# A change to a kernel

A Trainium2 kernel in raw Bass. Each change is traced through the code before it is run; then its result is given, and at the end why.

## The inputs

From the reference program:

~~~python
kernel_name = 'mk_prb_d1_jaxref_r4_a749c7'
~~~

The reference program's inputs, by name, type and shape:

~~~text
L0_attn_x: float32 [8, 512, 256]
L0_attn_Wq: float32 [256, 1024]
L0_attn_Wk: float32 [256, 1024]
L0_attn_Wv: float32 [256, 1024]
L0_attn_proj: float32 [64, 64]
L0_attn_Wo: float32 [1024, 256]
L0_attn_bo: float32 [256]
L0_ffn_g1: float32 [256]
L0_ffn_g2: float32 [256]
L0_ffn_wq: float32 [256, 256]
L0_ffn_wk: float32 [256, 64]
L0_ffn_wv: float32 [256, 64]
L0_ffn_wo: float32 [256, 256]
L0_ffn_gate: float32 [256, 4]
L0_ffn_w1: float32 [4, 256, 768]
L0_ffn_w2: float32 [4, 768, 256]
L0_ffn_w3: float32 [4, 256, 768]
~~~

## The kernel

This version passes the check below. Parts that the changes do not touch are left out, as marked.

~~~python
from contextlib import ExitStack
import concourse.bass as bass
from concourse import mybir
F32 = mybir.dt.float32
F32R = mybir.dt.float32r
BF16 = mybir.dt.bfloat16
ALU = mybir.AluOpType
ACT = mybir.ActivationFunctionType
AX = mybir.AxisListType.X
P = 128
B, S, D = 8, 512, 256
NJ = S // P
KT = D // P
LN_EPS = 1e-5
RMS_EPS = 1.1920928955078125e-07
LIN_EPS = 1e-6
NH, NKV, HD = 16, 4, 16
NU = NH // 2
NQ = NH // 4
PARTS_Q = ((0, 0), (16, 1), (48, 0))
PARTS_K = ((0, 0), (16, 0), (48, 1))
SHIFT_ROW = 32
P_OFF = (0, 512, 1024, 896)
# ... lines 24 to 30 stand in the diff
    def __init__(self, sem, per):
        self.sem, self.per, self.b, self.k = sem, per, 0, 0
    def start(self, b):
        self.b, self.k = b, 0
    def link(self, eng, ins):
        self.k += 1
        assert self.k <= self.per, "more steps than counted"
        ins.then_inc(self.sem, 1)
        eng.wait_ge(self.sem, self.b * self.per + self.k)
    def end(self):
        assert self.k == self.per, (self.k, self.per)
def first(b):
    return isinstance(b, int) and b == 0
def mm3(nc, out, lh, ll, rh, rl, start, stop):
    nc.tensor.matmul(out, lh, rh, start=start, stop=False)
    nc.tensor.matmul(out, lh, rl, start=False, stop=False)
    return nc.tensor.matmul(out, ll, rh, start=False, stop=stop)
def softmax_attention(nc, x, g1, wq, wk, wv, wo, ident_d, mask_d, cos_d, sin_d, qk_d, y2_d):
    x_v = x.rearrange("b (j p) d -> b p j d", p=P)
    y2_v = y2_d.rearrange("b (j p) d -> b p j d", p=P)
    qk_v = qk_d.rearrange("h (T p) t -> p T h t", p=P)
    with ExitStack() as ctx:
        def sb(name, shape, dt=F32):
            return ctx.enter_context(nc.sbuf_tensor(name, shape, dt))
        def sem(name):
            return ctx.enter_context(nc.semaphore(name))
        ident = sb("ident", [P, P])
# ... lines 58 to 60 left out
        cos = sb("cos", [P, S])
        sin = sb("sin", [P, S])
        g1c = sb("g1c", [P, KT])
        WQ, WK, WV = 2 * D, 4 * 64, NKV * HD
        wA = [sb(f"wA{i}", [P, KT, WQ + WK + WV], F32R) for i in range(2)]
        wO = [sb(f"wO{i}", [P, KT, D], F32R) for i in range(2)]
        zrow = sb("zrow", [2, 1, S])
        x_sb = sb("x_sb", [P, NJ, D])
# ... lines 69 to 74 left out
        mhalf = sb("mhalf", [P, 2 * NJ])
        xr = sb("xr", [P, NJ, D])
        xrT = [sb(f"xrT{i}", [P, KT, S], F32R) for i in range(2)]
        rc = sb("rc", [P, 3, S])
        rs = sb("rs", [P, 3, S])
# ... lines 80 to 89 left out
        oT = sb("oT", [P, 2, S])
# ... lines 91 to 94 left out
        ps = ctx.enter_context(nc.psum_tensor("ps", [P, 8, 512], F32))
        FRONT, MAXB, EXPB, PVB, TAILB = 0, 1, 4, 6, 7
        consts_loaded = sem("consts_loaded")
        weights_loaded = sem("weights_loaded")
        pool_prep = Steps(sem("pool_prep_step"), 1)
        dve_prep = Steps(sem("dve_prep_step"), 3)
        weights_ready = sem("weights_ready")
        zeros_ready = sem("zeros_ready")
        mask_turned = sem("mask_turned")
        x_loaded = sem("x_loaded")
# ... lines 105 to 107 left out
        ln_steps = Steps(sem("ln_step"), 6)
# ... lines 109 to 112 left out
        parts_steps = Steps(sem("parts_step"), 6)
# ... lines 114 to 125 left out
        ot_psum = sem("ot_psum")
        ot_recip = sem("ot_recip")
        ot_evac = sem("ot_evac")
# ... lines 129 to 184 left out
        def load_stacks(sp, f, e, par, half):
# ... lines 186 to 189 left out
            elif first(f):
                sp.wait_ge(zeros_ready, 1)
            if half == 0:
                sp.wait_ge(parts_stored, 16 * 3 * (f + 1))
            sp.dma_start(q[SHIFT_ROW:SHIFT_ROW + 65:64, us, :],
                         zrow[:].broadcast_to([2, NU // 2, S])).then_inc(stacked[half], 16)
            for a in range(2):
                for r, h in PARTS_Q:
                    src = qk_d[h, 0:NH * HD, :].rearrange("(u a c) t -> a c u t", a=2, c=HD)
                    sp.dma_start(q[64 * a + r:64 * a + r + HD, us, :], src[a][:, us, :]).then_inc(stacked[half], 16)
                for r, h in PARTS_K:
                    src = qk_d[h, NH * HD:(NH + NKV) * HD, :].rearrange("(g c) t -> c g t", c=HD)
                    sp.dma_start(k[64 * a + r:64 * a + r + HD, a, gs, :], src[:, gs, :]).then_inc(stacked[half], 16)
        def pe_part(pe, f, m, e, t, par):
            for what, n, k in order(f, m, e, t):
                if what == "front":
                    bank = ps[:, FRONT, :]
# ... lines 207 to 252 left out
                elif what == "exp":
# ... lines 254 to 258 left out
                    at = 0
# ... lines 260 to 333 left out
        def dve_part(dve, f, m, e, t, par):
# ... lines 335 to 339 left out
            for what, n, k in order(f, m, e, t):
                bank = ps[:, FRONT, :]
# ... lines 342 to 356 left out
                elif what == "rows":
# ... lines 358 to 360 left out
                    for j in range(NJ):
                        nc.vector.tensor_scalar(xr[:, j, :], x_sb[:, j, :], mv[:, j, 0:1], sc[:, j:j + 1],
                                                ALU.subtract, ALU.mult).then_inc(xr_ready, 1)
                elif what == "front":
                    if n < KT:
                        dve.wait_ge(front_hi, KT * f + n + 1)
                        nc.vector.tensor_tensor(xrT[1][:, n, :], bank, xrT[0][:, n, :].bitcast(F32),
                                                ALU.subtract).then_inc(front_evac, 1)
                    elif n < 8:
# ... lines 370 to 373 left out
                        nc.vector.tensor_tensor((rs if rot else rc)[:, T, :], bank, (sin if rot else cos)[:],
                                                ALU.mult).then_inc(front_evac, 1)
# ... lines 376 to 379 left out
                elif what == "max":
# ... lines 381 to 384 left out
                    src = ps[:, MAXB + i % 3, 0:w * len(heads)].rearrange("p (a k) -> p a k", k=w)
                    if len(heads) == 2:
                        dst = negm[:, j, n:n + NU + 1:NU]
                    else:
                        dst = negm[:, j, heads[0] * NU + n:heads[0] * NU + n + 1]
                    nc.vector.tensor_reduce(dst, src, AX, ALU.max, negate=True).then_inc(max_evac, 1)
# ... lines 391 to 395 left out
                elif what == "ot":
                    dve.wait_ge(ot_psum, NQ * e + n + 1)
                    o = ps[:, TAILB, :].rearrange("p (j s c) -> p j s c", j=NJ, s=4)
                    nc.vector.reciprocal(rsum[:], o[:, :, :, HD]).then_inc(ot_recip, 1)
                    dve.wait_ge(ot_recip, NQ * e + n + 1)
                    nc.vector.tensor_tensor(on2[:, :, n * 64:(n + 1) * 64].rearrange("p j (s c) -> p j s c", s=4),
                                            o[:, :, :, 0:HD], rsum[:].unsqueeze(3).broadcast_to([P, NJ, 4, HD]),
                                            ALU.mult).then_inc(ot_evac, 1)
                elif what == "tail":
                    if n < KT:
                        dve.wait_ge(tail_hi, KT * t + n + 1)
                        nc.vector.tensor_tensor(o2T[1][:, n, :], ps[:, TAILB, :], o2T[0][:, n, :].bitcast(F32),
                                                ALU.subtract).then_inc(tail_evac, 1)
# ... lines 409 to 415 left out
        def pool_part(pool, f, m, e, t, par):
            if f is None:
                return
            if not first(f):
                pool.wait_ge(xr_ready, NJ * f)
            pool.dma_start(x_sb[:], x_v[f]).then_inc(x_loaded, 16)
            pool.wait_ge(stats_ready, f + 1)
            nc.gpsimd.tensor_tensor(inv[:].rearrange("p a j -> p (a j)"), vin[:].rearrange("p a j -> p (a j)"),
                                    mhalf[:], ALU.pow).then_inc(roots_ready, 1)
            parts_steps.start(f)
            for T in range(3):
                pool.wait_ge(front_evac, NF * f + 2 * T + 4)
                if T == 0 and not first(f):
                    pool.wait_ge(parts_stored, 16 * 3 * f)
                parts_steps.link(pool, nc.gpsimd.tensor_tensor(qk[:, 0, T, :], rc[:, T, :], rs[:, T, :], ALU.add))
                parts_steps.link(pool, nc.gpsimd.tensor_tensor(rc[:, T, :], rc[:, T, :], rs[:, T, :], ALU.add))
                nc.gpsimd.tensor_tensor(qk[:, 1, T, :], rc[:, T, :], qk[:, 0, T, :].bitcast(F32),
                                        ALU.subtract).then_inc(parts_ready, 1)
            parts_steps.end()
# ... lines 435 to 448 left out
        def _(sp):
            sp.dma_start(ident[:], ident_d).then_inc(consts_loaded, 16)
# ... lines 451 to 455 left out
            sp.dma_start(raw[:, :, D:D + WV], wk.rearrange("(k p) n -> p k n", p=P)).then_inc(weights_loaded, 16)
            sp.dma_start(raw[:, :, D + WV:D + 2 * WV], wv.rearrange("(k p) n -> p k n", p=P)).then_inc(weights_loaded, 16)
            sp.dma_start(on2[:, 0:KT, :], wo.rearrange("(k p) n -> p k n", p=P)).then_inc(weights_loaded, 16)
            program(sp, sync_part)
            sp.wait_ge(y2_stored, 16 * B)
        @block.tensor
        def _(pe):
            pe.wait_ge(consts_loaded, 16 * 5)
            nc.tensor.transpose(ps[:, TAILB, 0:P], mask, ident[:]).then_inc(mask_turned, 1)
            pe.wait_ge(weights_ready, 2)
            pe.wait_ge(zeros_ready, 1)
# ... lines 467 to 471 left out
        def _(pool):
# ... lines 473 to 481 left out
            last.then_inc(zeros_ready, 1)
            program(pool, pool_part)
        @block.vector
        def _(dve):
# ... lines 486 to 499 left out
            for kt in range(KT):
# ... lines 501 to 504 left out
                for src, at, n in ((qv, D, D), (kv, WQ + P, WV), (kv, WQ + P + WV, WV)):
                    dst = hi[:, kt, at:at + n].rearrange("p (h c) -> p h c", c=HD)
                    nc.vector.tensor_scalar(dst[:, :, 0:8], src[:, :, 8:16], -1.0, None, ALU.mult)
                    nc.vector.tensor_copy(dst[:, :, 8:16], src[:, :, 0:8])
                for at in (WQ, WQ + WV):
                    nc.vector.tensor_copy(hi[:, kt, at:at + WV], raw[:, kt, D:D + WV])
            dve_prep.link(dve, nc.vector.tensor_copy(wO[0][:], on2[:, 0:KT, :]))
            for kt in range(KT):
                h32 = hi[:, kt, :].bitcast(F32)
                qv = raw[:, kt, 0:D].rearrange("p (h c) -> p h c", c=HD)
                kv = raw[:, kt, D:D + WV].rearrange("p (h c) -> p h c", c=HD)
                for src, at, n in ((raw[:, kt, 0:D], 0, D), (raw[:, kt, D:D + WV], WQ, WV),
                                   (raw[:, kt, D:D + WV], WQ + WV, WV), (raw[:, kt, D + WV:D + 2 * WV], WQ + WK, WV)):
                    nc.vector.tensor_tensor(lo[:, kt, at:at + n], src, h32[:, at:at + n], ALU.subtract)
                for src, at, n in ((qv, D, D), (kv, WQ + P, WV), (kv, WQ + P + WV, WV)):
                    dst = lo[:, kt, at:at + n].rearrange("p (h c) -> p h c", c=HD)
                    h = h32[:, at:at + n].rearrange("p (h c) -> p h c", c=HD)
                    nc.vector.scalar_tensor_tensor(out=dst[:, :, 0:8], in0=src[:, :, 8:16], scalar=-1.0, in1=h[:, :, 0:8],
                                                   op0=ALU.mult, op1=ALU.subtract)
                    nc.vector.tensor_tensor(dst[:, :, 8:16], src[:, :, 0:8], h[:, :, 8:16], ALU.subtract)
            dve_prep.link(dve, nc.vector.tensor_tensor(wO[1][:], on2[:, 0:KT, :], wO[0][:].bitcast(F32), ALU.subtract))
            dve.wait_ge(zeros_ready, 1)
# ... lines 527 to 532 left out
def linear_attention(nc, x, wq, wk, wv, proj, wo, bo, ident_d, y2_d, z_d, r1_d):
    def tiles(ap):
        return ap.rearrange("b (j p) d -> b p j d", p=P)
    x_v, y2_v, z_v, r1_v = map(tiles, (x, y2_d, z_d, r1_d))
    with ExitStack() as ctx:
        def sb(name, shape, dt=F32):
            return ctx.enter_context(nc.sbuf_tensor(name, shape, dt))
        def sem(name):
            return ctx.enter_context(nc.semaphore(name))
        ident = sb("ident2", [P, P])
        pblk = sb("pblk", [P, P])
        bob = sb("bob", [P, D])
        mhalf = sb("mhalf2", [P, NJ])
        WQ, WK, WV = ([sb(f"{n}{i}", [P, KT, INNER], F32R) for i in range(2)] for n in ("WQ", "WK", "WV"))
        WO = [sb(f"WO{i}", [P, NP_, D], F32R) for i in range(2)]
        x_sb = sb("x2_sb", [P, NJ, D])
        xn = sb("xn", [P, NJ, D])
        st = sb("st2", [P, NJ, 6])
        pad = sb("pad2", [P, 1])
        mv = sb("mv2", [P, NJ, 2])
        vin = sb("vin2", [P, NJ])
        inv = sb("inv2", [P, NJ])
        xb = sb("xb", [P, NJ, D])
# ... lines 556 to 570 stand in the diff
        turned = sem("w_turned")
        turned_copied = sem("w_turned_copied")
        folded = sem("w_folded")
        hi_made = sem("w_hi_made")
# ... lines 575 to 582 stand in the diff
        xn_ready = sem("xn_ready")
        r1_ready = sem("r1_ready")
        r1_stored = sem("r1_stored")
        xb_ready = sem("xb_ready")
        ring_psum = sem("ring_psum")
        t_hi = sem("t_hi")
# ... lines 589 to 607 stand in the diff
                eng.wait_ge(ring_evac_dve, NRD * base + KT + u + 1)
            elif u < 16 and u % 4 >= 2:
                eng.wait_ge(ring_evac_act, NRA * base + 2 * (u // 4) + u % 4 - 1)
            elif u < 16:
                eng.wait_ge(ring_evac_dve, NRD * base + KT + 2 * (u // 4) + u % 4 + 1)
            else:
                eng.wait_ge(ring_evac_dve, NRD * base + KT + 8 + (u - 16) + 1)
        def pe_turn(pe, n):
            for kt in range(KT):
                if not first(n):
                    ring_free(pe, n - 1, NR - KT + kt)
                if kt == 0:
                    pe.wait_ge(xn_ready, NJ * n + NJ)
# ... lines 621 to 626 stand in the diff
                j, w, half = u // 4, (WK, WK, WV, WV)[u % 4], u % 2
                ring_free(pe, b, u)
                for kt in range(KT):
                    l = [xnT[i][:, kt, j * P:(j + 1) * P] for i in range(2)]
# ... lines 631 to 695 stand in the diff
                nc.scalar.copy(xnT[0][:, kt, :], ps[:, RING + kt, :]).then_inc(t_hi, 1)
        def act_part(act, b, n):
            if not first(b):
                act.wait_ge(kv_psum, b)
# ... lines 700 to 732 stand in the diff
                last = nc.vector.bn_stats(st[:, j, :], x_sb[:, j, :])
            ln_steps.link(dve, last)
            nc.vector.memset(pad[:], 0.0)
            for j in range(NJ):
                last = nc.vector.bn_aggr(mv[:, j, :], st[:, j, :])
            ln_steps.link(dve, last)
# ... lines 739 to 750 stand in the diff
        def dve_turn(dve, n):
            for kt in range(KT):
# ... lines 753 to 758 stand in the diff
            for j in range(NJ):
                for h in range(2):
# ... lines 761 to 834 stand in the diff
            sp.dma_start(r1[:], y2_v[n]).then_inc(y2_loaded, 16)
        def sync_part(sp, b, n):
            sp.wait_ge(r1_ready, b + 1)
# ... lines 838 to 845 stand in the diff
                part(eng, b, b + 1)
            part(eng, B - 1, None)
        block = ctx.enter_context(nc.Block())
        @block.sync
        def _(sp):
            sp.dma_start(ident[:], ident_d).then_inc(consts_loaded, 16)
            sp.dma_start(bob[:], bo.rearrange("(a d) -> a d", a=1).broadcast_to([P, D])).then_inc(consts_loaded, 16)
            sp.wait_ge(pblk_zero, 1)
            for a in range(2):
# ... lines 855 to 866 stand in the diff
        def _(pe):
            pe.wait_ge(consts_loaded, 16 * 4)
            for i in range(2):
                pe.wait_ge(w_loaded, 16 * 4)
                for p in range(NP_):
                    for kt in range(KT):
                        c = p * D + kt * P
                        last = nc.tensor.transpose(ps[:, c // 512, c % 512:c % 512 + P],
                                                   kf[:, 2 * i + kt, p * P:(p + 1) * P], ident[:])
# ... lines 876 to 878 left out
                    pe.wait_ge(lo_made, 1)
                for kt in range(KT):
                    for p in range(NP_):
                        c = p * P
                        last = nc.tensor.matmul(ps[:, 4 + 2 * kt + c // 512, c % 512:c % 512 + P],
                                                qf[:, p // 2, (p % 2) * D + kt * P:(p % 2) * D + (kt + 1) * P], pblk[:],
# ... lines 885 to 900 stand in the diff
                if i:
                    act.wait_ge(folded, 1)
                nc.scalar.copy(qf[:, 0:4, :], ps[:, 0:4, :]).then_inc(turned_copied, 1)
                act.wait_ge(folded, i + 1)
                for kt in range(KT):
                    nc.scalar.copy(w[0][:, kt, :].rearrange("p (b n) -> p b n", b=2),
# ... lines 907 to 940 stand in the diff
                    last = nc.vector.tensor_tensor(w[1][:, kt, :].rearrange("p (b n) -> p b n", b=2),
                                                   ps[:, 4 + 2 * kt:6 + 2 * kt, :],
# ... lines 943 to 951 stand in the diff
    z_v, r1_v, out_v = map(tiles, (z_d, r1_d, out))
    with ExitStack() as ctx:
        def sb(name, shape, dt=F32):
            return ctx.enter_context(nc.sbuf_tensor(name, shape, dt))
        def sem(name):
            return ctx.enter_context(nc.semaphore(name))
        ident = sb("ident3", [P, P])
        g2c = sb("g2c", [P, KT])
        mhalf = sb("mhalf3", [P, NJ])
# ... lines 961 to 976 left out
        xfT = [sb(f"xfT{i}", [P, KT, S], F32R) for i in range(2)]
        NHR = 3
        hT = [sb(f"hT{i}", [P, NHR, S], F32R) for i in range(2)]
# ... lines 980 to 984 left out
        over = sb("over", [P, NJ, NE, NE])
        rank = sb("rank", [P, NJ, NE])
        comb = sb("comb", [P, NJ, NE])
        ps = ctx.enter_context(nc.psum_tensor("ps3", [P, 8, 512], F32))
        YB = 4
        consts_loaded = sem("consts3_loaded")
        w_loaded = [sem(f"w3_loaded{i}") for i in range(3)]
        hi_steps = Steps(sem("w3_hi"), 3 * NE)
        w_split = sem("w3_split")
        gate_steps0 = Steps(sem("gate_prep"), 2)
        zeros_ready = sem("zeros3_ready")
        r1_loaded = sem("r1_loaded")
        z_loaded = sem("z_loaded")
        n_steps = Steps(sem("norm3_step"), 3)
# ... lines 999 to 1006 left out
        gate_steps = Steps(sem("gate_step"), 10)
# ... lines 1008 to 1014 left out
        y_psum = sem("y3_psum")
        y_used = sem("y3_used")
        y_evac = sem("y3_evac")
# ... lines 1018 to 1035 left out
        def pe_part(pe, b, n):
# ... lines 1037 to 1049 left out
            def down(i):
                e, m = divmod(i, NM)
                pe.wait_ge(h_lo, NH_ * b + i + 1)
                if m == 0 and not (first(b) and e == 0):
                    pe.wait_ge(y_evac, NE * b + e)
# ... lines 1055 to 1068 left out
        def act_turn(act, n):
            for kt in range(KT):
                act.wait_ge(xt_psum, KT * n + kt + 1)
                nc.scalar.copy(xfT[0][:, kt, :], ps[:, kt, :]).then_inc(xt_hi, 1)
# ... lines 1073 to 1075 left out
        def act_part(act, b, n):
            for i in range(NH_ + 1):
# ... lines 1078 to 1084 left out
                if i:
# ... lines 1086 to 1091 left out
                    nc.scalar.copy(hT[0][:, k % NHR, :], h32[:, k % 2, :]).then_inc(h_hi, 1)
# ... lines 1093 to 1095 left out
        def dve_norm(dve, n):
            n_steps.start(n)
            dve.wait_ge(r1_loaded, 16 * (n + 1))
            for j in range(NJ):
                last = nc.vector.bn_stats(st[:, j, :], r1[:, j, :])
            n_steps.link(dve, last)
            nc.vector.memset(pad[:], 0.0)
            for j in range(NJ):
                last = nc.vector.bn_aggr(mv[:, j, :], st[:, j, :])
            n_steps.link(dve, last)
            mean, var = (mv[:, :, i:i + 1].rearrange("p j o -> p (j o)") for i in range(2))
            n_steps.link(dve, nc.vector.tensor_tensor(ms[:], mean, mean, ALU.mult))
            nc.vector.scalar_tensor_tensor(out=ms[:], in0=ms[:], scalar=RMS_EPS, in1=var,
                                           op0=ALU.add, op1=ALU.add).then_inc(ms_ready, 1)
            n_steps.end()
            dve.wait_ge(roots_ready, n + 1)
            if not first(n):
                dve.wait_ge(xt_psum, KT * n)
            for j in range(NJ):
                nc.vector.tensor_scalar(xf[:, j, :], r1[:, j, :], inv[:, j:j + 1], None, ALU.mult).then_inc(xf_ready, 1)
        def dve_turn(dve, n):
            for kt in range(KT):
                dve.wait_ge(xt_hi, KT * n + kt + 1)
                nc.vector.tensor_tensor(xfT[1][:, kt, :], ps[:, kt, :], xfT[0][:, kt, :].bitcast(F32),
                                        ALU.subtract).then_inc(xt_lo, 1)
        def dve_gate(dve, n):
# ... lines 1122 to 1128 left out
            nc.vector.tensor_tensor(lg[:], lg[:], wide(lmax[:]), ALU.subtract).then_inc(lmax_ready, 1)
# ... lines 1130 to 1179 left out
        def pool_norm(pool, n):
            pool.wait_ge(ms_ready, n + 1)
            nc.gpsimd.tensor_tensor(inv[:], ms[:], mhalf[:], ALU.pow).then_inc(roots_ready, 1)
        def pool_part(pool, b, n):
            if n is not None:
                pool_load(pool, n)
            for i in range(NH_):
                pool.wait_ge(h_hi, NH_ * b + i + 1)
                nc.gpsimd.tensor_tensor(hT[1][:, i % NHR, :], h32[:, i % 2, :], hT[0][:, i % NHR, :].bitcast(F32),
                                        ALU.subtract).then_inc(h_lo, 1)
                if i == 11 and n is not None:
                    pool_norm(pool, n)
            if n is not None:
                pool_acc(pool, n)
# ... lines 1194 to 1197 left out
        def pool_load(pool, n):
            if not first(n):
                pool.wait_ge(acc_ready, n)
                pool.wait_ge(xf_ready, NJ * n)
            pool.dma_start(r1, r1_v[n]).then_inc(r1_loaded, 16)
# ... lines 1203 to 1253 left out
        def _(dve):
# ... lines 1255 to 1263 left out
            for i, (e, k) in enumerate(CH):
                dve.wait_ge(w_loaded[i % 3], 16 * (i // 3 + 1))
                if k < 2:
                    w = (W1, W3)[k]
                    src = chunk(i).rearrange("p (k n) -> p k n", n=HID)
# ... lines 1269 to 1275 left out
                else:
                    src = chunk(i).rearrange("p (k n) -> p k n", n=D)
# ... lines 1278 to 1287 left out
def build(nc, t, out):
    qk_d = nc.dram_tensor("qk_scratch", (2, 3 * P, S), F32).ap()
    y2_d = nc.dram_tensor("y2_scratch", (B, S, D), F32).ap()
    z_d = nc.dram_tensor("z_scratch", (B, S, D), F32).ap()
    r1_d = nc.dram_tensor("r1_scratch", (B, S, D), F32).ap()
# ... lines 1293 to 1323 left out
~~~

## The check

Each version is built for the chip and then run in the instruction-level simulator with its race detector on. The run must end, and the outputs must be finite and agree with the reference within bounds. A version can fail by a data race, a semaphore race, a deadlock, NaN or inf, wrong values, a read of memory that it has not written, or a refusal by the build. The simulator fills memory that was never written with NaN and refuses most reads of bytes that still belong to an earlier tile.

## Change 1, to the kernel above

~~~diff
--- before.py
+++ after.py
@@ -24,7 +24,6 @@
 LH, LD = 16, 64
 INNER = LH * LD
 NP_ = LH // 2
-PW = 2 * LD + 2
 NE, HID = 4, 768
 NM = HID // P
 class Steps:
@@ -556,15 +555,19 @@
         r1 = sb("r1", [P, NJ, D])
         xnT = [sb(f"xnT{i}", [P, KT, S], F32R) for i in range(2)]
         kf = sb("kf", [P, NJ, INNER])
-        va = sb("va", [P, NJ, NP_, PW])
-        kvb = sb("kvb", [P, NP_, PW])
+        va = sb("va", [P, NJ, INNER])
+        blk = sb("blk", [P, P])
+        ones = sb("ones", [P, 1])
+        epsb = sb("epsb", [P, 1])
+        KV = [sb(f"KV{i}", [P, NP_, P], F32R) for i in range(2)]
+        KW = [sb(f"KW{i}", [P, NP_, D], F32R) for i in range(2)]
+        ksb = sb("ksb", [P, NP_, P])
         qf = sb("qf", [P, NP_, S])
-        den = sb("den", [P, NP_, 2])
-        rden = sb("rden", [P, NP_, 2])
-        on = sb("on", [P, 2, INNER])
-        oT = [sb(f"loT{i}", [P, 2, NP_, P], F32R) for i in range(2)]
+        NDN = 4
+        dn = sb("dn", [P, NDN, S])
+        QS = [sb(f"QS{i}", [P, NP_, S], F32R) for i in range(2)]
         ps = ctx.enter_context(nc.psum_tensor("ps2", [P, 8, 512], F32))
-        RING, OTB, KVB, YB = 0, 2, 4, 7
+        RING, KVB, DB, SUMB, YB = 0, 2, 4, 6, 7
         consts_loaded = sem("consts2_loaded")
         w_loaded = sem("w2_loaded")
         pblk_zero = sem("pblk_zero")
@@ -575,8 +578,10 @@
         lo_made = sem("w_lo_made")
         pool_lo_made = sem("w_pool_lo_made")
         zeros_ready = sem("zeros2_ready")
+        mhalf_ready = sem("mhalf2_ready")
         x_loaded = sem("x2_loaded")
         y2_loaded = sem("y2_loaded")
+        xb_loaded = sem("xb_loaded")
         stats_ready = sem("stats2_ready")
         roots_ready = sem("roots2_ready")
         ln_steps = Steps(sem("ln2_step"), 2)
@@ -589,19 +594,25 @@
         ring_evac_dve = sem("ring_evac_dve")
         ring_evac_act = sem("ring_evac_act")
         kv_psum = sem("kv_psum")
-        kv_evac = sem("kv_evac")
-        num_psum = sem("num_psum")
-        num_steps = Steps(sem("num_step"), 2 * NJ)
-        num_evac = sem("num_evac")
-        ot_psum = sem("ot2_psum")
-        ot_hi = sem("ot2_hi")
-        ot_evac = sem("ot2_evac")
+        kv_hi = sem("kv_hi")
+        kv_lo = sem("kv_lo")
+        sums_psum = sem("sums_psum")
+        ksb_ready = sem("ksb_ready")
+        den_psum = sem("den_psum")
+        dn_ready = sem("dn_ready")
+        div_steps = Steps(sem("div_step"), NP_)
+        qs_ready = sem("qs_ready")
+        qs_hi = sem("qs_hi")
+        qs_lo = sem("qs_lo")
+        kw_psum = sem("kw_psum")
+        kw_hi = sem("kw_hi")
+        kw_lo = sem("kw_lo")
         y_psum = sem("y_psum")
         y_evac = sem("y_evac")
         z_stored = sem("z_stored")
         NR = 16 + NP_ + KT
         NRD, NRA = 8 + NP_ + KT, 8
-        NUM = [(KVB + i // 3, (i % 3) * PW) for i in range(NP_)]
+        NKW = NP_ // 2
         def ring_free(eng, base, u):
             u -= 2
             if u < 0:
@@ -621,6 +632,17 @@
                 for j in range(NJ):
                     last = nc.tensor.transpose(ps[:, RING + kt, j * P:(j + 1) * P], xn[:, j, kt * P:(kt + 1) * P], ident[:])
                 last.then_inc(ring_psum, 1)
+        def pe_out(pe, e, j):
+            if j == 0:
+                pe.wait_ge(qs_lo, NP_ * (e + 1))
+                pe.wait_ge(kw_lo, NKW * (e + 1))
+            elif j == 2:
+                pe.wait_ge(y_evac, 2 * e + 1)
+            for p in range(NP_):
+                l = [QS[i][:, p, j * P:(j + 1) * P] for i in range(2)]
+                last = mm3(nc, ps[:, YB, (j % 2) * D:(j % 2 + 1) * D], *l, KW[0][:, p, :], KW[1][:, p, :],
+                           p == 0, p == NP_ - 1)
+            last.then_inc(y_psum, 1)
         def pe_part(pe, b, n):
             pe.wait_ge(ring_evac_dve, NRD * b + KT)
             for u in range(16):
@@ -631,65 +653,56 @@
                     r = [w[i][:, kt, half * 512:(half + 1) * 512] for i in range(2)]
                     last = mm3(nc, ps[:, RING + u % 2, :], *l, *r, kt == 0, kt == KT - 1)
                 last.then_inc(ring_psum, 1)
-            pe.wait_ge(ring_evac_dve, NRD * b + KT + 8)
-            pe.wait_ge(ring_evac_act, NRA * (b + 1))
-            if not first(b):
-                pe.wait_ge(num_evac, NJ * b)
-            for p in range(NP_):
-                bank, at = NUM[p]
-                for j in range(NJ):
-                    last = nc.tensor.matmul(ps[:, bank, at:at + PW], kf[:, j, p * P:(p + 1) * P], va[:, j, p, :],
-                                            start=(j == 0), stop=(j == NJ - 1))
-            last.then_inc(kv_psum, 1)
-            for p in range(NP_):
-                u = 16 + p
-                ring_free(pe, b, u)
+                if u % 4 == 3 and not first(b):
+                    pe_out(pe, b - 1, j)
+            def query(p):
+                ring_free(pe, b, 16 + p)
                 for kt in range(KT):
                     l = [WQ[i][:, kt, p * P:(p + 1) * P] for i in range(2)]
-                    last = mm3(nc, ps[:, RING + u % 2, :], *l, xnT[0][:, kt, :], xnT[1][:, kt, :], kt == 0, kt == KT - 1)
+                    last = mm3(nc, ps[:, RING + p % 2, :], *l, xnT[0][:, kt, :], xnT[1][:, kt, :], kt == 0, kt == KT - 1)
                 last.then_inc(ring_psum, 1)
-            pe.wait_ge(kv_evac, b + 1)
-            pe.wait_ge(ring_evac_dve, NRD * b + KT + 8 + NP_)
-            def num(j):
-                if j:
-                    pe.wait_ge(num_evac, NJ * b + j)
-                for p in range(NP_):
-                    bank, at = NUM[p]
-                    last = nc.tensor.matmul(ps[:, bank, at:at + PW], qf[:, p, j * P:(j + 1) * P], kvb[:, p, :],
-                                            start=True, stop=True)
-                last.then_inc(num_psum, 1)
-            def turn(j):
-                pe.wait_ge(num_evac, NJ * b + j + 1)
-                for h in range(2):
-                    if not (first(b) and j == 0):
-                        pe.wait_ge(ot_evac, 2 * NJ * b + 2 * j + h - 1)
-                    for p in range(4):
-                        pp = 4 * h + p
-                        last = nc.tensor.transpose(ps[:, OTB + h, p * P:(p + 1) * P], on[:, j % 2, pp * P:(pp + 1) * P], ident[:])
-                    last.then_inc(ot_psum, 1)
-            def out(j):
-                pe.wait_ge(ot_evac, 2 * NJ * b + 2 * j + 2)
-                if j % 2 == 0 and not (first(b) and j == 0):
-                    pe.wait_ge(y_evac, 2 * b + j // 2)
-                for p in range(NP_):
-                    l = [oT[i][:, j % 2, p, :] for i in range(2)]
-                    last = mm3(nc, ps[:, YB, (j % 2) * D:(j % 2 + 1) * D], *l, WO[0][:, p, :], WO[1][:, p, :],
-                               p == 0, p == NP_ - 1)
-                last.then_inc(y_psum, 1)
-            num(0)
-            num(1)
-            turn(0)
-            out(0)
-            num(2)
-            turn(1)
-            out(1)
-            num(3)
-            turn(2)
-            out(2)
-            turn(3)
+            def den(p):
+                if p >= 2:
+                    pe.wait_ge(dn_ready, NP_ * b + p - 1)
+                elif not first(b):
+                    pe.wait_ge(kw_lo, NKW * b - 1 + p)
+                if p == 0:
+                    pe.wait_ge(ksb_ready, b + 1)
+                pe.wait_ge(ring_evac_dve, NRD * b + KT + 8 + p + 1)
+                nc.tensor.matmul(ps[:, DB + p % 2, :], ksb[:, p, :], qf[:, p, :], start=True, stop=True).then_inc(den_psum, 1)
+            query(0)
+            query(1)
+            pe.wait_ge(ring_evac_dve, NRD * b + KT + 8)
+            for p in range(NP_):
+                for j in range(NJ):
+                    last = nc.tensor.matmul(ps[:, SUMB, p:p + 1], kf[:, j, p * P:(p + 1) * P], ones[:],
+                                            start=(j == 0), stop=(j == NJ - 1))
+            last.then_inc(sums_psum, 1)
+            pe.wait_ge(ring_evac_act, NRA * (b + 1))
+            for p in range(NP_):
+                for j in range(NJ):
+                    last = nc.tensor.matmul(ps[:, KVB + p // 4, (p % 4) * P:(p % 4 + 1) * P], va[:, j, p * P:(p + 1) * P],
+                                            kf[:, j, p * P:(p + 1) * P], start=(j == 0), stop=(j == NJ - 1))
+            last.then_inc(kv_psum, 1)
+            for p in range(2, NP_):
+                query(p)
+                den(p - 2)
             if n is not None:
                 pe_turn(pe, n)
-            out(3)
+            den(NP_ - 2)
+            den(NP_ - 1)
+            for i in range(NKW):
+                if i == 0:
+                    pe.wait_ge(kv_lo, 2 * (b + 1))
+                if i < 2:
+                    pe.wait_ge(dn_ready, NP_ * (b + 1) - 1 + i)
+                else:
+                    pe.wait_ge(kw_lo, NKW * b + i - 1)
+                for a in range(2):
+                    p = 2 * i + a
+                    last = mm3(nc, ps[:, DB + i % 2, a * D:(a + 1) * D], KV[0][:, p, :], KV[1][:, p, :],
+                               WO[0][:, p, :], WO[1][:, p, :], True, True)
+                last.then_inc(kw_psum, 1)
         def act_turn(act, n):
             for kt in range(KT):
                 act.wait_ge(ring_psum, NR * n + kt + 1)
@@ -700,33 +713,43 @@
             for j in range(NJ):
                 for h in range(2):
                     act.wait_ge(ring_psum, NR * b + KT + 4 * j + 2 + h + 1)
-                    nc.scalar.copy(va[:, j, 4 * h:4 * h + 4, 0:P],
-                                   ps[:, RING + h, :].rearrange("p (q c) -> p q c", c=P)).then_inc(ring_evac_act, 1)
+                    nc.scalar.copy(va[:, j, h * 512:(h + 1) * 512], ps[:, RING + h, :]).then_inc(ring_evac_act, 1)
             act.wait_ge(kv_psum, b + 1)
-            if not first(b):
-                act.wait_ge(num_psum, NJ * b)
-            for bank in range(3):
-                m = min(3, NP_ - 3 * bank)
-                for a in range(2):
-                    r = slice(64 * a, 64 * a + 64)
-                    src = ps[r, KVB + bank, 0:m * PW].rearrange("p (q c) -> p q c", c=PW)
-                    dst = kvb[r, 3 * bank:3 * bank + m, :]
-                    nc.scalar.copy(dst[:, :, LD * a:LD * a + LD], src[:, :, LD * a:LD * a + LD])
-                    last = nc.scalar.copy(dst[:, :, P + a:P + a + 1], src[:, :, P + a:P + a + 1])
-            last.then_inc(kv_evac, 1)
-            for j in range(NJ):
-                for h in range(2):
-                    act.wait_ge(ot_psum, 2 * NJ * b + 2 * j + h + 1)
-                    if j < 2:
-                        if not first(b):
-                            act.wait_ge(y_psum, NJ * b - 2 + j + 1)
-                    else:
-                        act.wait_ge(y_psum, NJ * b + j - 1)
-                    nc.scalar.copy(oT[0][:, j % 2, 4 * h:4 * h + 4, :],
-                                   ps[:, OTB + h, :].rearrange("p (q c) -> p q c", c=P)).then_inc(ot_hi, 1)
+            for a in range(2):
+                nc.scalar.copy(diagonal(KV[0], a), ps_diagonal(a)).then_inc(kv_hi, 1)
+            def den(p):
+                act.wait_ge(den_psum, NP_ * b + p + 1)
+                if p >= NDN or not first(b):
+                    act.wait_ge(qs_lo, NP_ * b + p - NDN + 1)
+                nc.scalar.activation(dn[:, p % NDN, :], ps[:, DB + p % 2, :], ACT.Identity, bias=epsb[:]).then_inc(dn_ready, 1)
+            def high(p):
+                act.wait_ge(qs_ready, NP_ * b + p + 1)
+                nc.scalar.copy(QS[0][:, p, :], dn[:, p % NDN, :]).then_inc(qs_hi, 1)
+            def kw(i):
+                act.wait_ge(kw_psum, NKW * b + i + 1)
+                nc.scalar.copy(KW[0][:, 2 * i:2 * i + 2, :], ps[:, DB + i % 2, :].rearrange("p (a d) -> p a d", a=2)
+                               ).then_inc(kw_hi, 1)
+            den(0)
+            den(1)
+            for p in range(2, NP_ - 2):
+                high(p - 2)
+                den(p)
+            high(NP_ - 4)
             if n is not None:
                 act_turn(act, n)
-        def dve_norm(dve, n):
+            den(NP_ - 2)
+            high(NP_ - 3)
+            den(NP_ - 1)
+            high(NP_ - 2)
+            kw(0)
+            high(NP_ - 1)
+            for i in range(1, NKW):
+                kw(i)
+        def diagonal(t, a):
+            return t[64 * a:64 * a + 64, :, LD * a:LD * a + LD]
+        def ps_diagonal(a):
+            return ps[64 * a:64 * a + 64, KVB:KVB + 2, :].rearrange("p b (q c) -> p (b q) c", c=P)[:, :, LD * a:LD * a + LD]
+        def dve_stats(dve, n):
             ln_steps.start(n)
             dve.wait_ge(x_loaded, 16 * (n + 1))
             for j in range(NJ):
@@ -739,12 +762,14 @@
             nc.vector.tensor_scalar(vin[:], mv[:, :, 1:2].rearrange("p j o -> p (j o)"), LN_EPS, None,
                                     ALU.add).then_inc(stats_ready, 1)
             ln_steps.end()
+        def dve_xn(dve, n):
             dve.wait_ge(roots_ready, n + 1)
             if not first(n):
                 dve.wait_ge(ring_psum, NR * (n - 1) + KT)
             for j in range(NJ):
                 nc.vector.tensor_scalar(xn[:, j, :], x_sb[:, j, :], mv[:, j, 0:1], inv[:, j:j + 1],
                                         ALU.subtract, ALU.mult).then_inc(xn_ready, 1)
+        def dve_r1(dve, n):
             dve.wait_ge(xn_ready, NJ * (n + 1))
             dve.wait_ge(y2_loaded, 16 * (n + 1))
             nc.vector.tensor_tensor(r1[:], r1[:], xn[:], ALU.add).then_inc(r1_ready, 1)
@@ -753,6 +778,11 @@
                 dve.wait_ge(t_hi, KT * n + kt + 1)
                 nc.vector.tensor_tensor(xnT[1][:, kt, :], ps[:, RING + kt, :], xnT[0][:, kt, :].bitcast(F32),
                                         ALU.subtract).then_inc(ring_evac_dve, 1)
+        def dve_z(dve, e, i):
+            dve.wait_ge(y_psum, NJ * e + 2 * i + 2)
+            dve.wait_ge(xb_ready, e + 1)
+            nc.vector.tensor_tensor(xb[:, 2 * i:2 * i + 2, :], ps[:, YB, :].rearrange("p (j d) -> p j d", j=2),
+                                    xb[:, 2 * i:2 * i + 2, :], ALU.add).then_inc(y_evac, 1)
         def dve_part(dve, b, n):
             if not first(b):
                 dve.wait_ge(kv_psum, b)
@@ -761,74 +791,69 @@
                     dve.wait_ge(ring_psum, NR * b + KT + 4 * j + h + 1)
                     nc.vector.tensor_scalar(kf[:, j, h * 512:(h + 1) * 512], ps[:, RING + h, :], 0.0, LIN_EPS,
                                             ALU.max, ALU.add).then_inc(ring_evac_dve, 1)
-            if not first(b):
-                dve.wait_ge(num_psum, NJ * b)
-            for p in range(NP_):
+                if n is not None and j < 3:
+                    (dve_stats, dve_xn, dve_r1)[j](dve, n)
+                if j % 2 and not first(b):
+                    dve_z(dve, b - 1, j // 2)
+            def query(p):
+                if p == 0 and not first(b):
+                    dve.wait_ge(den_psum, NP_ * b)
                 dve.wait_ge(ring_psum, NR * b + KT + 16 + p + 1)
                 nc.vector.tensor_scalar(qf[:, p, :], ps[:, RING + p % 2, :], 0.0, LIN_EPS,
                                         ALU.max, ALU.add).then_inc(ring_evac_dve, 1)
-            if n is not None:
-                dve_norm(dve, n)
-            num_steps.start(b)
-            def num(j):
-                dve.wait_ge(num_psum, NJ * b + j + 1)
-                if j > 1:
-                    dve.wait_ge(ot_psum, 2 * NJ * b + 2 * (j - 1))
-                elif not first(b):
-                    dve.wait_ge(ot_psum, 2 * NJ * b - 2 * (1 - j))
-                for bank in range(3):
-                    m = min(3, NP_ - 3 * bank)
-                    src = ps[:, KVB + bank, 0:m * PW].rearrange("p (q c) -> p q c", c=PW)
-                    last = nc.vector.tensor_scalar(den[:, 3 * bank:3 * bank + m, :], src[:, :, P:PW], LIN_EPS, None, ALU.add)
-                num_steps.link(dve, last)
-                num_steps.link(dve, nc.vector.reciprocal(rden[:], den[:]))
-                for bank in range(3):
-                    m = min(3, NP_ - 3 * bank)
-                    src = ps[:, KVB + bank, 0:m * PW].rearrange("p (q c) -> p q c", c=PW)
-                    for a in range(2):
-                        dst = on[:, j % 2, :].rearrange("p (q a c) -> p q a c", a=2, c=LD)[:, 3 * bank:3 * bank + m, a, :]
-                        r = rden[:, 3 * bank:3 * bank + m, a:a + 1].broadcast_to([P, m, LD])
-                        last = nc.vector.tensor_tensor(dst, src[:, :, LD * a:LD * a + LD], r, ALU.mult)
-                last.then_inc(num_evac, 1)
-            def low(j):
-                for h in range(2):
-                    dve.wait_ge(ot_hi, 2 * NJ * b + 2 * j + h + 1)
-                    nc.vector.tensor_tensor(oT[1][:, j % 2, 4 * h:4 * h + 4, :],
-                                            ps[:, OTB + h, :].rearrange("p (q c) -> p q c", c=P),
-                                            oT[0][:, j % 2, 4 * h:4 * h + 4, :].bitcast(F32),
-                                            ALU.subtract).then_inc(ot_evac, 1)
-            def z(i):
-                dve.wait_ge(y_psum, NJ * b + 2 * i + 2)
-                dve.wait_ge(xb_ready, b + 1)
-                nc.vector.tensor_tensor(xb[:, 2 * i:2 * i + 2, :], ps[:, YB, :].rearrange("p (j d) -> p j d", j=2),
-                                        xb[:, 2 * i:2 * i + 2, :], ALU.add).then_inc(y_evac, 1)
-            num(0)
-            num(1)
-            low(0)
-            num(2)
-            low(1)
-            z(0)
-            num(3)
-            low(2)
-            low(3)
+            def over(p):
+                dve.wait_ge(dn_ready, NP_ * b + p + 1)
+                div_steps.link(dve, nc.vector.reciprocal(dn[:, p % NDN, :], dn[:, p % NDN, :]))
+            def scale(p):
+                nc.vector.tensor_tensor(dn[:, p % NDN, :], dn[:, p % NDN, :], qf[:, p, :], ALU.mult).then_inc(qs_ready, 1)
+            div_steps.start(b)
+            query(0)
+            query(1)
+            dve.wait_ge(sums_psum, b + 1)
+            nc.vector.tensor_tensor(ksb[:], blk[:].unsqueeze(1).broadcast_to([P, NP_, P]),
+                                    ps[:, SUMB, 0:NP_].unsqueeze(2).broadcast_to([P, NP_, P]), ALU.mult).then_inc(ksb_ready, 1)
+            for a in range(2):
+                dve.wait_ge(kv_hi, 2 * b + a + 1)
+                nc.vector.tensor_tensor(diagonal(KV[1], a), ps_diagonal(a), diagonal(KV[0], a).bitcast(F32),
+                                        ALU.subtract).then_inc(kv_lo, 1)
+            query(2)
+            for p in range(3, NP_):
+                query(p)
+                over(p - 3)
+                scale(p - 3)
+            over(NP_ - 3)
+            scale(NP_ - 3)
             if n is not None:
                 dve_turn(dve, n)
-            z(1)
-            num_steps.end()
+            for p in range(NP_ - 2, NP_):
+                over(p)
+                scale(p)
+            div_steps.end()
+            for i in range(NKW):
+                dve.wait_ge(kw_hi, NKW * b + i + 1)
+                nc.vector.tensor_tensor(KW[1][:, 2 * i:2 * i + 2, :], ps[:, DB + i % 2, :].rearrange("p (a d) -> p a d", a=2),
+                                        KW[0][:, 2 * i:2 * i + 2, :].bitcast(F32), ALU.subtract).then_inc(kw_lo, 1)
         def pool_norm(pool, n):
             pool.wait_ge(stats_ready, n + 1)
             nc.gpsimd.tensor_tensor(inv[:], vin[:], mhalf[:], ALU.pow).then_inc(roots_ready, 1)
         def pool_bias(pool, b):
-            if not first(b):
-                pool.wait_ge(z_stored, 16 * b)
-            pool.wait_ge(x_loaded, 16 * (b + 1))
-            nc.gpsimd.tensor_tensor(xb[:], x_sb[:], bob[:].unsqueeze(1).broadcast_to([P, NJ, D]),
+            pool.wait_ge(xb_loaded, 16 * (b + 1))
+            nc.gpsimd.tensor_tensor(xb[:], xb[:], bob[:].unsqueeze(1).broadcast_to([P, NJ, D]),
                                     ALU.add).then_inc(xb_ready, 1)
         def pool_load(pool, n):
             if not first(n):
-                pool.wait_ge(xb_ready, n)
                 pool.wait_ge(xn_ready, NJ * n)
             pool.dma_start(x_sb[:], x_v[n]).then_inc(x_loaded, 16)
+        def pool_part(pool, b, n):
+            if n is not None:
+                pool_load(pool, n)
+                pool_norm(pool, n)
+            for p in range(NP_):
+                pool.wait_ge(qs_hi, NP_ * b + p + 1)
+                nc.gpsimd.tensor_tensor(QS[1][:, p, :], dn[:, p % NDN, :], QS[0][:, p, :].bitcast(F32),
+                                        ALU.subtract).then_inc(qs_lo, 1)
+                if p == NP_ // 2:
+                    pool_bias(pool, b)
         def sync_load(sp, n):
             if not first(n):
                 sp.wait_ge(r1_stored, 16 * n)
@@ -838,8 +863,13 @@
             sp.dma_start(r1_v[b], r1[:]).then_inc(r1_stored, 16)
             if n is not None:
                 sync_load(sp, n)
-            sp.wait_ge(y_evac, 2 * (b + 1))
-            sp.dma_start(z_v[b], xb[:]).then_inc(z_stored, 16)
+            if not first(b):
+                sync_z(sp, b - 1)
+                sp.wait_ge(z_stored, 16 * b)
+            sp.dma_start(xb[:], x_v[b]).then_inc(xb_loaded, 16)
+        def sync_z(sp, e):
+            sp.wait_ge(y_evac, 2 * (e + 1))
+            sp.dma_start(z_v[e], xb[:]).then_inc(z_stored, 16)
         def program(eng, part):
             part(eng, 0, 1)
             with eng.Fori(1, B - 1) as b:
@@ -855,12 +885,13 @@
                 sp.dma_start(pblk[64 * a:64 * a + 64, 64 * a:64 * a + 64], proj).then_inc(consts_loaded, 16)
             for i, w in enumerate((wq, wk)):
                 sp.dma_start(kf[:, 2 * i:2 * i + 2, :], w.rearrange("(k p) n -> p k n", p=P)).then_inc(w_loaded, 16)
-            sp.dma_start(va[:, 0:2, :, :].rearrange("p j q c -> p (j q c)")[:, 0:KT * INNER].rearrange("p (k n) -> p k n", k=KT),
+            sp.dma_start(va[:, 0:KT, :],
                          wv.rearrange("(k p) n -> p k n", p=P)).then_inc(w_loaded, 16)
-            sp.dma_start(on[:].rearrange("p a n -> p (a n)").rearrange("p (k n) -> p k n", k=NP_),
+            sp.dma_start(dn[:].rearrange("p a n -> p (a n)").rearrange("p (k n) -> p k n", k=NP_),
                          wo.rearrange("(k p) n -> p k n", p=P)).then_inc(w_loaded, 16)
             sync_load(sp, 0)
             program(sp, sync_part)
+            sync_z(sp, B - 1)
             sp.wait_ge(z_stored, 16 * B)
             sp.wait_ge(r1_stored, 16 * B)
         @block.tensor
@@ -885,16 +916,17 @@
                                                 start=True, stop=True)
                 last.then_inc(folded, 1)
             pe.wait_ge(lo_made, 2)
-            pe.wait_ge(zeros_ready, 1)
+            pe.wait_ge(zeros_ready, 3)
             pe.wait_ge(pool_lo_made, 2)
             pe_turn(pe, 0)
             program(pe, pe_part)
+            for j in range(NJ):
+                pe_out(pe, B - 1, j)
         @block.scalar
         def _(act):
             act.wait_ge(w_loaded, 16 * 4)
-            nc.scalar.copy(WV[0][:], va[:, 0:2, :, :].rearrange("p j q c -> p (j q c)")[:, 0:KT * INNER]
-                           .rearrange("p (k n) -> p k n", k=KT)).then_inc(hi_made, 1)
-            nc.scalar.copy(WO[0][:], on[:].rearrange("p a n -> p (a n)").rearrange("p (k n) -> p k n", k=NP_)
+            nc.scalar.copy(WV[0][:], va[:, 0:KT, :]).then_inc(hi_made, 1)
+            nc.scalar.copy(WO[0][:], dn[:].rearrange("p a n -> p (a n)").rearrange("p (k n) -> p k n", k=NP_)
                            ).then_inc(hi_made, 1)
             for i, w in enumerate((WQ, WK)):
                 act.wait_ge(turned, i + 1)
@@ -907,34 +939,36 @@
                                    ps[:, 4 + 2 * kt:6 + 2 * kt, :]).then_inc(hi_made, 1)
             act.wait_ge(lo_made, 2)
             act.wait_ge(pool_lo_made, 2)
-            act.wait_ge(zeros_ready, 1)
+            act.wait_ge(zeros_ready, 3)
             act_turn(act, 0)
             program(act, act_part)
         @block.gpsimd
         def _(pool):
             nc.gpsimd.memset(pblk[:], 0.0).then_inc(pblk_zero, 1)
-            nc.gpsimd.memset(mhalf[:], -0.5)
-            nc.gpsimd.memset(kvb[:], 0.0)
+            nc.gpsimd.memset(mhalf[:], -0.5).then_inc(mhalf_ready, 1)
+            pool.wait_ge(mhalf_ready, 1)
             pool.wait_ge(hi_made, 2)
-            nc.gpsimd.tensor_tensor(WO[1][:], on[:].rearrange("p a n -> p (a n)").rearrange("p (k n) -> p k n", k=NP_),
+            nc.gpsimd.tensor_tensor(WO[1][:], dn[:].rearrange("p a n -> p (a n)").rearrange("p (k n) -> p k n", k=NP_),
                                     WO[0][:].bitcast(F32), ALU.subtract).then_inc(pool_lo_made, 1)
-            nc.gpsimd.tensor_tensor(WV[1][:], va[:, 0:2, :, :].rearrange("p j q c -> p (j q c)")[:, 0:KT * INNER]
-                                    .rearrange("p (k n) -> p k n", k=KT), WV[0][:].bitcast(F32),
+            nc.gpsimd.tensor_tensor(WV[1][:], va[:, 0:KT, :], WV[0][:].bitcast(F32),
                                     ALU.subtract).then_inc(pool_lo_made, 1)
-            pool.wait_ge(pool_lo_made, 2)
-            nc.gpsimd.memset(va[:, :, :, P:PW].rearrange("p j q c -> p (j q) c"), 1.0).then_inc(zeros_ready, 1)
             pool_load(pool, 0)
             pool_norm(pool, 0)
             pool.wait_ge(consts_loaded, 16 * 4)
-            pool_bias(pool, 0)
-            def pool_part(pool, b, n):
-                if n is not None:
-                    pool_load(pool, n)
-                    pool_norm(pool, n)
-                    pool_bias(pool, n)
             program(pool, pool_part)
         @block.vector
         def _(dve):
+            nc.vector.memset(ones[:], 1.0)
+            nc.vector.memset(epsb[:], LIN_EPS)
+            nc.vector.memset(blk[:], 0.0).then_inc(zeros_ready, 1)
+            dve.wait_ge(zeros_ready, 1)
+            for i in range(2):
+                last = nc.vector.tensor_copy(KV[i][:], blk[:].unsqueeze(1).broadcast_to([P, NP_, P]))
+            last.then_inc(zeros_ready, 1)
+            dve.wait_ge(zeros_ready, 2)
+            for a in range(2):
+                last = nc.vector.memset(blk[64 * a:64 * a + 64, 64 * a:64 * a + 64], 1.0)
+            last.then_inc(zeros_ready, 1)
             for i, w in enumerate((WQ, WK)):
                 for kt in range(KT):
                     dve.wait_ge(hi_made, 2 + 2 * i + kt + 1)
@@ -943,9 +977,13 @@
                                                    w[0][:, kt, :].rearrange("p (b n) -> p b n", b=2).bitcast(F32),
                                                    ALU.subtract)
                 last.then_inc(lo_made, 1)
-            dve_norm(dve, 0)
+            dve_stats(dve, 0)
+            dve_xn(dve, 0)
+            dve_r1(dve, 0)
             dve_turn(dve, 0)
             program(dve, dve_part)
+            for i in range(2):
+                dve_z(dve, B - 1, i)
 def experts(nc, g2, gate, w1, w2, w3, ident_d, z_d, r1_d, out):
     def tiles(ap):
         return ap.rearrange("b (j p) d -> b p j d", p=P)
~~~

### Trace

1. The hunks in order.
- Constants: `PW` goes.
- Buffers: `va` becomes [P,NJ,INNER]. `kvb`, `den`, `rden`, `on`, `oT` go. `blk`, `ones`, `epsb`, `KV`, `KW`, `ksb`, `dn`, `QS` come. Banks are RING 0-1, KVB 2-3, DB 4-5, SUMB 6, YB 7.
- Semaphores: `mhalf_ready`, `xb_loaded` and the kv/den/qs/kw sets are new.
- PE: `pe_out(b-1, j)` runs inside block b; `query`, sums, kv, `den` and KW products replace num/turn/out.
- ACT: flat `va` copies, KV diagonals, `den`/`high`/`kw`.
- DVE: the norm is split in three, `dve_z` is delayed a block, and `over`/`scale` are new.
- Pool and sync: QS lows, in-place bias, `xb` reload, `sync_z`.
- Prologues: `dn` stages `wo`, and DVE makes the zeros and ones.

2. Algebra. kv uses lhsT `va`, rhs `kf`, giving [v,k]. KW uses lhsT `KV` [v,k], rhs `WO` [v,D], giving [k,D]. The output uses `QS` [k,token] as lhsT. `ksb` = `blk` times key sums, so its product with `qf` gives each head's denominator on all 64 of its partitions, and `bias=epsb[:]` adds the epsilon. The values agree algebraically. `KV` off-diagonals are zero from the two `tensor_copy` calls, and only diagonals are rewritten.

3. Space: does the new set fit 224-16 = about 208 KiB? WQ/WK/WV 49152 -> 51216. WO 16384 -> 67600. x_sb, xn 8192 -> 75792. Small statistics 164 -> 75956. xb, r1 8192 -> 84148. xnT 8192 -> 92340. kf, va 32768 -> 125108. blk, ones, epsb 520 -> 125628. KV 8192 -> 133820. KW 16384 -> 150204. ksb 4096 -> 154300. qf 16384 -> 170684. dn 8192 -> 178876. QS 32768 -> 211644. That leaves about 1,200 bytes, enough for padding eight small tensors to 32 bytes; any builder constants are not visible.

4. Prologue bytes. `dn` is 4*512 = 2048 = 8*256, so `wo` fits. ACT first overwrites `dn` and `va` after `act.wait_ge(pool_lo_made, 2)`. DVE increments `zeros_ready` three times: blk zero (after ones and epsb on the same FIFO), KV zero, blk ones. PE and ACT wait for 3. The DVE waits between them order the blk read against its rewrite. `mhalf_ready` orders the memset against the pow.

5. Ring counts. A block gives `ring_psum` 16+8+2 = 26 = NR and `ring_evac_dve` 8+8+2 = 18 = NRD. PE issues all eight queries before `pe_turn`, and DVE runs all eight before `dve_turn`, so the order matches. query(0) has u=14, ACT count 8b+7; query(1) gives 8b+8; query(2) waits for qf 0. `pe_turn` waits for qf 6 and 7. Banks stay u%2.

6. Could the new interleaving lock up? PE: q2 d0 q3 d1 q4 d2 q5 d3 q6 d4 q7 d5 turn d6 d7. d2 needs dn_ready 8b+1, from ACT den(0), which needs d0. d4 needs ACT den(2), after high(0), which needs scale(0); DVE issues that after query(3), which PE supplied before d1. q7 needs qf 5, after over(1), scale(1). d5 needs dn_ready 4, from ACT den(3), after high(1). The turn needs qf 7, behind over(3), needing the same den(3). ACT then takes high(2), den(4), high(3), den(5), high(4), turn. high(4) needs over(4), after den(4). DVE over(5) needs den(5), issued before ACT's turn. Then over(6) waits for ACT den(6), from d6 after the turn. d7 needs dn_ready 6. ACT kw(0) needs PE i=0, which needs dn_ready 7; high(7) needs scale(7) from den(7), already done. No cycle forms.

7. `dn` slots. den(4) waits qs_lo 8b+1, slot 0's reader p=0. den(0) of block b waits 8b-3 = 8(b-1)+5, the reader of p=4. den(7) waits for reader 3. ACT's own high(p) is covered by the same wait: Pool raises `qs_lo` only after waiting for `qs_hi`, which high(p) increments. DVE `over` links before `scale` reads; eight links match `Steps(...,NP_)`.

8. DB banks. PE den(0) of block b waits kw_lo 4b-1, so KW i=2 has left bank 4; den(1) waits 4b for bank 5. KW i=0 waits dn_ready 8b+7 (p=6, bank 4), i=1 waits 8b+8. i=2 waits 4b+1 and i=3 waits 4b+2. DVE lows wait for kw_hi, so ACT and DVE do not overlap in one bank.

9. KVB and SUMB. DVE reads half a after kv_hi; while it reads partitions 0-63, ACT may read 64-127. The Trainium skill's PSUM page says different quadrants of one bank do not collide. The next kv write follows PE's `kv_lo, 2 * (b + 1)`. Sums are re-written only after den(0)'s `ksb_ready`. Could later `start` flags spoil earlier column groups? Each group finishes before the next starts, and per that page only bits clear, not data. The same holds for the two halves in KW and YB.

10. YB. `pe_out(e,2)` waits y_evac 2e+1. `pe_out(e,0)` has no y_evac wait, which looks open for bank 7. It waits `kw_lo, NKW * (e + 1)`, incremented at the end of DVE block e, while `dve_z(e-1,1)` ran at j=3 of that block in the same strict FIFO. After the loop, e=7 has the same cover.

11. WAR on operands. `ksb` and `qf` rewrite after DVE's `den_psum, NP_ * b`. `QS` of block b is written after den_psum of b, which PE issues after the last `pe_out(b-1,3)`. `KW` follows kw_psum of b likewise. `KV[0]` follows kv_psum, after the previous KW products in PE order. `kf` and `va` rewrite after kv_psum; the sums precede it on PE.

12. DVE delayed work. At j=1 `dve_z(b-1,0)` needs y_psum 4(b-1)+2, from PE after u=7, whose ring_free asks for u=5, already evacuated by DVE's kf for j=1. At j=3 likewise u=13. pe_out(b-1,0) needs qs_lo 8b and kw_lo 4b, both completed by block b-1's programs. `dve_stats(n)` needs x_loaded from pool_part(b), waiting only for xn_ready 4n. `dve_xn` needs roots and ring_psum 26b+2, the turn already done. `dve_r1` needs y2_loaded, issued by sync_part(b) before its `sync_z`.

13. xb. Block b: `sync_z(b-1)` waits y_evac 2b, then `z_stored, 16 * b`, then loads x into xb. Pool bias waits xb_loaded 16(b+1) at p=4, and pool is reachable since y_evac 2b comes in DVE's kf phase. `dve_z` waits xb_ready. At b=0 the load has neither the `sync_z` nor the `z_stored` wait before it. The final `sync_z(B-1)` makes eight stores, matching 16*B. Each DMA semaphore has one transfer outstanding.

14. Legality. `ps_diagonal` merges b and q because 4*128 = 512. GpSimd touches only `dn`, `QS`, `xb` in SBUF. `ksb` has one PSUM input. F32R operands are all written as F32R. The sums and den matmuls use plain F32 on both sides, with output widths 1 and 512, within one bank.

15. Weighing: no printed place yields a fault. The riskiest access is `pe_out(e,0)` writing bank 7 without its own evacuation wait, closed by `pe.wait_ge(kw_lo, NKW * (e + 1))`. Residual doubt lies in the space margin of about 1,200 bytes. The forecast is a pass.

Verdict before the run: it passes the check (chance of passing: 87 in 100).

### Result

The version passed the check.

## Why change 1 passed

A near version failed with a data race:

~~~text
RaceCondition: Single-core race (core 0)
READ(mhalf2) without proper synchronization with prior op WRITE(mhalf2) which is Pool instruction #106, but this READ is only synchronized with Pool instructions through #105.
Prior Instruction I-8459 :  PL Memset out=[dt.float32@mhalf2_set:[[4, 128], [1, 4]]] mode=Const constant=3204448256 
Current Instruction I-8465 :  PL TensorTensor wait:S[stats2_ready]>=1 out=[dt.float32@inv2_set:[[4, 128], [1, 4]]] in=[dt.float32@vin2_set:[[4, 128], [1, 4]], dt.float32@mhalf2_set:[[4, 128], [1, 4]]] op=AluOpType.pow  update:S[roots2_ready]++1
~~~

From that version to this one:

~~~diff
--- before.py
+++ after.py
@@ -579,4 +579,5 @@
         pool_lo_made = sem("w_pool_lo_made")
         zeros_ready = sem("zeros2_ready")
+        mhalf_ready = sem("mhalf2_ready")
         x_loaded = sem("x2_loaded")
         y2_loaded = sem("y2_loaded")
@@ -945,5 +946,6 @@
         def _(pool):
             nc.gpsimd.memset(pblk[:], 0.0).then_inc(pblk_zero, 1)
-            nc.gpsimd.memset(mhalf[:], -0.5)
+            nc.gpsimd.memset(mhalf[:], -0.5).then_inc(mhalf_ready, 1)
+            pool.wait_ge(mhalf_ready, 1)
             pool.wait_ge(hi_made, 2)
             nc.gpsimd.tensor_tensor(WO[1][:], dn[:].rearrange("p a n -> p (a n)").rearrange("p (k n) -> p k n", k=NP_),
~~~

The place easiest to break is the first `pow` on Pool, which reads `mhalf`. The old prologue had `pool.wait_ge(pool_lo_made, 2)`. It waited for two tensor_tensor results issued on Pool after the `mhalf` memset, so it also covered that memset. This change removes the wait along with the `memset(va...)` behind it, leaving `nc.gpsimd.memset(mhalf[:], -0.5)` with no wait of its own before `pool_norm(pool, 0)`.

`.then_inc(mhalf_ready, 1)` and `pool.wait_ge(mhalf_ready, 1)` now close it. The near version lacks only these and the semaphore. Its message names the pair: Memset I-8459, Pool instruction #106, and TensorTensor I-8465 reading `mhalf2`, ordered only through #105. #105 is likely the `pblk` memset just before. The only wait printed on the reader, `stats2_ready`, did not cover #106.

The deciding rule comes from the message: the checker wants synchronization (a wait or an explicit drain) even between a Pool write and a later Pool read of the same bytes. The Trainium skill's GPSIMD engine reference states the chip hazard for partitions that a different Q7 core wrote. Both operands here are 128 partitions of one tensor from its start, so each core reads its own writes. The near fault is likely the checker's alone; on a chip, not run.

The trace in hindsight. The forecast was right. Step 4 decided it: "`mhalf_ready` orders the memset against the pow". It did not name the removed `pool.wait_ge(pool_lo_made, 2)` that had done this before.

Step 13 is false in "Each DMA semaphore has one transfer outstanding": `w_loaded` and `consts_loaded` collect four each, waited for as `16 * 4`. Step 14 is false in "GpSimd touches only `dn`, `QS`, `xb`": it also writes `pblk`, `mhalf`, `WO[1]`, `WV[1]` and `inv`, reads `va`, `vin`, `bob`, `WO[0]` and `WV[0]`, and loads `x_sb` by DMA; all are SBUF.

Step 3's total recounts to 211644, with about 1,200 bytes left; the build settles that doubt in the tool. The pass also settles the deadlock and bank questions of steps 6 to 10 for the simulator, not the chip.

To carry over. When a change deletes a wait on a Pool semaphore, list every earlier Pool write that the wait also covered, constants set by memset included, and find the wait that now orders each before its Pool reader.
